# A change to a kernel

A Trainium2 kernel in raw Bass. Each change is traced through the code before it is run; then its result is given, and at the end why.

## The inputs

From the reference program:

~~~python
kernel_name = 'mk_flamingo_gated_d4_seqx_r4_e1ae16'
~~~

The reference program's inputs, by name, type and shape:

~~~text
x: float32 [8, 256, 256]
ctx_1024: float32 [8, 77, 256]
mask_BxS2_bf1: bool [8, 77]
g_xattn: float32 [4]
g_ffn: float32 [4]
L0_xattn_fm_w: float32 [16, 16]
L0_xattn_fm_b: float32 [16]
L0_xattn_fc_w: float32 [256, 512]
L0_xattn_fc_b: float32 [256]
L0_ffn_weight: float32 [256, 256]
L1_xattn_Wq: float32 [256, 256]
L1_xattn_bq: float32 [256]
L1_xattn_Wk: float32 [256, 256]
L1_xattn_bk: float32 [256]
L1_xattn_Wv: float32 [256, 256]
L1_xattn_bv: float32 [256]
L1_ffn_W1: float32 [1024, 256]
L1_ffn_b1: float32 [1024]
L1_ffn_W2: float32 [256, 1024]
L1_ffn_b2: float32 [256]
L2_xattn_wq_w: float32 [256, 256]
L2_xattn_wq_b: float32 [256]
L2_xattn_wk_w: float32 [256, 256]
L2_xattn_wk_b: float32 [256]
L2_xattn_wv_w: float32 [256, 256]
L2_xattn_wv_b: float32 [256]
L2_xattn_wo_w: float32 [256, 256]
L2_xattn_wo_b: float32 [256]
L2_ffn_router_w: float32 [8, 256]
L2_ffn_w1: float32 [8, 256, 1024]
L2_ffn_w2: float32 [8, 1024, 256]
L3_xattn_W1: float32 [256, 256]
L3_xattn_b1: float32 [256]
L3_xattn_W2: float32 [256, 256]
L3_xattn_b2: float32 [256]
L3_xattn_gamma: float32 [256]
L3_xattn_beta: float32 [256]
L3_ffn_weights: float32 [256, 256]
L3_ffn_scale: float32 [256]
L3_ffn_bias: float32 [256]
~~~

## The kernel

This version passes the check below. Parts that the changes do not touch are left out, as marked.

~~~python
B, S, D = 8, 256, 256
P = 128
CH = D // P
TT = B * S // P
TB = S // P
KEYS = 77
NK = B * KEYS
HALF = NK // 2
HEADS = 16
HG = 4
GR = HEADS // HG
GK = HG * KEYS
# ... lines 13 to 24 left out
def build(nc, a, out, phases=8):
# ... lines 26 to 34 left out
    with ctx:
# ... lines 36 to 47 left out
            def past(self, n):
                return n + (self.base + 1)
# ... lines 50 to 73 left out
        x = sb("x", [P, TT, D])
        xkeep = sb("xkeep", [P, TT, D])
# ... lines 76 to 151 left out
        st_a, mv_a, rs_a = ([sb(f"{n}_a{i}", [P, TB, w]) for i in range(2)] for n, w in (("st", 6), ("mv", 2), ("rs", 1)))
# ... lines 153 to 155 left out
        nm_l, nm_a, nm_b, nm_e = ([sb(f"nm_{n}{i}", [P, TB]) for i in range(2)] for n in "labe")
# ... lines 157 to 180 left out
        topv = sb("topv", [P, TT, 2])
        topi = sb("topi", [P, TT, 2])
        lower = sb("lower", [P, P])
        iota = sb("iota", [P, P + 4 * TT + MT])
        rown = sb("rown", [P, MT], i32)
        dest = sb("dest", [P, MT], i32)
        gate2 = sb("gate2", [P, TT, 2])
# ... lines 188 to 193 left out
        got = experts[:, 0:2 * TT * D].rearrange("p (b k t d) -> p b k t d", b=B, k=2, t=TB)
# ... lines 195 to 199 left out
        spots = ptall[:, 0:2 * TT * MT].bitcast(bf16).rearrange("p (q i j) -> p q i j", i=2, j=MT)
        here = ptall[:, 2 * TT * MT:3 * TT * MT].bitcast(bf16).rearrange("p (q j) -> p q j", j=MT)
# ... lines 202 to 208 left out
        xs_d = nc.dram_tensor("expert_in", [TT * P, D], f32).ap()
        yt_d = nc.dram_tensor("token_out", [3 * B * S + MT * P, D], f32).ap()
        L = (0, 3, 4)
        SC = B * GR
# ... lines 213 to 226 left out
        stat = shared("stat", {0: B, 4: TT, 5: B})
# ... lines 228 to 231 left out
        done = shared("done", {0: B, 3: TT, 4: TT})
        dve = shared("dve", {4: TT})
        prep_p = {n: counted(f"prep_p{n}") for n in (0,)}
        prep_a = {n: counted(f"prep_a{n}") for n in (0, 4)}
        prep_v = {n: counted(f"prep_v{n}") for n in (0, 1, 3, 4)}
# ... lines 237 to 255 left out
        f_p = shared("f_p", {0: B, 4: TT})
# ... lines 257 to 288 left out
        acs, ar, an, at1, ak, aq, aqc = (sem(n) for n in ("acs", "ar", "an", "at1", "ak", "aq", "aqc"))
        asp, ab, ae, atp, apt, av, ad = (sem(n) for n in ("asp", "ab", "ae", "atp", "apt", "av", "ad"))
        gc, gr, gn, gm, gs, gbi, gqm, gq2 = (sem(n) for n in ("gc", "gr", "gn", "gm", "gs", "gbi", "gqm", "gq2"))
        gf, gk, gh, ghb, gge, ghm = (sem(n) for n in ("gf", "gk", "gh", "ghb", "gge", "ghm"))
        ghs, ghq, ghz, ght, ghc, go = (sem(n) for n in ("ghs", "ghq", "ghz", "ght", "ghc", "go"))
        c7, r7, n7, t7, k7, sc7, sb7, e7 = fc, fr, fn, ft, fk, asp, ab, ae
        tp7, pt7, pv7, dv7, xa7, ra7, za7, te7 = atp, apt, av, ad, acs, ar, an, at1
# ... lines 296 to 315 left out
        N4 = SC
# ... lines 317 to 327 left out
        def _(sp):
# ... lines 329 to 356 left out
            if phases >= 6:
# ... lines 358 to 363 left out
                sp.wait_ge(done[3].sem, done[3].past(TT))
# ... lines 365 to 368 left out
                sp.wait_ge(done[4].sem, done[4].past(TT))
# ... lines 370 to 396 left out
        def _(gp):
# ... lines 398 to 401 left out
            def post_scale(b, eps, means, scale, shift, ready, taken, out, base=0):
                p = b % 2
                gp.wait_ge(ready, base + b + 1)
                if b >= 2:
                    gp.wait_ge(taken, base + b - 1)
                n = own_p.mark(nc.gpsimd.tensor_scalar(scale[p][:, :, 0], means[p][:, :, 1], eps, None, ALU.add))
                gp.wait_ge(own_p.sem, n)
                n = own_p.mark(nc.gpsimd.tensor_tensor(scale[p][:, :, 0], scale[p][:, :, 0], mhalf[:, :], ALU.pow))
                gp.wait_ge(own_p.sem, n)
                for t in range(TB):
                    ins = nc.gpsimd.tensor_scalar(shift[p][:, t:t + 1], means[p][:, t, 0:1], scale[p][:, t, :], -1.0,
                                                  ALU.mult, ALU.mult)
                ins.then_inc(out, 1)
            def lx_scale(b):
                post_scale(b, 1e-5, mv_e, rs_e, nm_e, stat[0].sem, nrm[0].sem, rstd[0].sem, stat[0].past(0))
            def lx_keys(b):
                p = b % 2
                if b == 0:
                    gp.wait_ge(prep_a[0].sem, prep_a[0].past(8))
# ... lines 421 to 452 left out
            def mid_scales(b):
                big, fac = sm[:, :, 0, b], sm[:, :, 1, b]
                gp.wait_ge(gm, b + 1)
                n = own_p.mark(nc.gpsimd.tensor_scalar(fac, big, EPS_Q, 1.0 / QB, ALU.max, ALU.mult))
                nc.gpsimd.tensor_scalar(big, big, EPS_Q, wstat[:, 4:5], ALU.max, ALU.mult)
                gp.wait_ge(own_p.sem, n)
                nc.gpsimd.tensor_tensor(fac, fac, mone[:, :], ALU.pow).then_inc(gs, 1)
            def mid_bias(b):
                gp.wait_ge(gn, b + 1)
                nc.gpsimd.tensor_tensor(rows2(b), rows2(b), b2bc.unsqueeze(1).broadcast_to([P, TB, D]), ALU.add
                                        ).then_inc(gbi, 1)
            def mid_hidden(b, t):
                big, fac = sm[:, t, 2, b:b + 1], sm[:, t, 3, b:b + 1]
                gp.wait_ge(ghm, TB * b + t + 1)
                n = own_p.mark(nc.gpsimd.tensor_scalar(fac, big, EPS_Q, 1.0 / QB, ALU.max, ALU.mult))
                nc.gpsimd.tensor_scalar(big, big, EPS_Q, wstat[:, 5:6], ALU.max, ALU.mult)
                gp.wait_ge(own_p.sem, n)
                nc.gpsimd.tensor_tensor(fac, fac, mone[:, 0:1], ALU.pow).then_inc(ghs, 1)
            gp.wait_ge(pv_p[0].sem, pv_p[0].past(SC))
            for h in range(2):
                nc.gpsimd.memset(pair2[:, :, :, h, :, 16 - 16 * h:32 - 16 * h].rearrange("p b c h e -> p (b c) h e"),
                                 0.0).then_inc(z2_s, 1)
            gp.wait_ge(s_setp.sem, s_setp.past(3))
            if phases >= 4:
                def top_scale(q):
                    for p in range(2):
                        gp.wait_ge(stat[4].sem, stat[4].past(4 * q + 2 * p + 2))
                        if q:
                            gp.wait_ge(nrm[4].sem, nrm[4].past(2 * q - 1 + p))
                        else:
                            gp.wait_ge(fn, B)
                        n = own_p.mark(nc.gpsimd.tensor_scalar(rs_l[p][:, :, 0], mv[p][:, :, 1], 1e-5, None, ALU.add))
                        gp.wait_ge(own_p.sem, n)
                        n = own_p.mark(nc.gpsimd.tensor_tensor(rs_l[p][:, :, 0], rs_l[p][:, :, 0], mhalf[:, :], ALU.pow))
                        gp.wait_ge(own_p.sem, n)
                        for t in range(TB):
                            ins = nc.gpsimd.tensor_scalar(nm_l[p][:, t:t + 1], mv[p][:, t, 0:1], rs_l[p][:, t, :], -1.0,
                                                          ALU.mult, ALU.mult)
                        ins.then_inc(rstd[4].sem, 1)
                def l5_scale(b):
                    p = b % 2
                    gp.wait_ge(stat[5].sem, stat[5].past(b + 1))
                    if b >= 2:
                        gp.wait_ge(keep_s.sem, keep_s.past(b - 1))
                    n = own_p.mark(nc.gpsimd.tensor_scalar(rs_b[p][:, :, 0], mv_b[p][:, :, 1], 1e-5, None, ALU.add))
# ... lines 498 to 504 left out
                def top_pads(u):
                    return nc.gpsimd.memset(topv8[u][:, :, KEYS:PADDED], BIG)
# ... lines 507 to 512 left out
                def top_shift(i):
# ... lines 514 to 518 left out
                    if i + 2 < N4:
                        top_pads(u)
                def top_keys(q, p, c):
                    if q:
                        gp.wait_ge(sc_p[4].sem, sc_p[4].past(ITEMS * q - 5 + 4 * c + p))
                    if q == 1 and c == 0:
                        gp.wait_ge(done[3].sem, done[3].past(TT))
                    d2 = top_kb(q, p)[:, 2 * c:2 * c + 2, :].rearrange("p g (h k) -> p (g h) k", h=HG)
                    at = (2 * q + p) * KEYS
                    src = k2[:, c, at:at + KEYS].unsqueeze(1).broadcast_to([P, 8, KEYS])
                    sel = hsel[:, 4:12].unsqueeze(2).broadcast_to([P, 8, KEYS])
                    nc.gpsimd.tensor_tensor(d2, src, sel, ALU.mult).then_inc(kb_s[4].sem, 1)
                def top_bias(q, p):
                    gp.wait_ge(nrm[4].sem, nrm[4].past(2 * q + p + 1))
                    two = x[:, 4 * q + 2 * p:4 * q + 2 * p + 2, :]
                    nc.gpsimd.tensor_tensor(two, two, gb[:, 1:2, :].broadcast_to([P, TB, D]), ALU.add
                                            ).then_inc(xb_s[4].sem, 1)
                def top_norm(i):
                    u = i % 2
                    gp.wait_ge(rc_s, i + 1)
                    pv = flat(pr[u])
                    nc.gpsimd.tensor_tensor(pv, pv, rden[u][:, :].unsqueeze(2).broadcast_to([P, TB * HG, KEYS]),
                                            ALU.mult).then_inc(nm_s, 1)
                for k in range(B + 11):
                    if k < B:
                        post_scale(k, 1e-5, mv, rs_l, nm_l, fc, fn, fr)
                    if 0 <= k - 6 < B:
# ... lines 546 to 558 stand in the diff
                            top_pads(u)
                        top_scale(0)
                    if k in (16, 17):
                        if k == 16:
# ... lines 563 to 568 stand in the diff
                    if 1 <= k < N4 + 1:
                        top_shift(k - 1)
                    if k >= 2:
                        top_norm(k - 2)
                    q, j = k // ITEMS, k % ITEMS
                    if k + 1 < N4:
                        top_mask(k + 1)
                    if k < N4 and j in (4, 5):
                        top_bias(q, j - 4)
                    if q + 1 < PAIRS:
                        if j == 0:
                            top_scale(q + 1)
                        if j in (2, 3, 6, 7):
                            top_keys(q + 1, j % 2, j // 4)
                    if k == N4:
                        l5_scale(0)
# ... lines 585 to 587 left out
            if phases >= 6:
                gp.wait_ge(inv_h, 1)
                nc.gpsimd.tensor_tensor(spots[:, :, 1, :], here, iota[:, P + 2 * TT:P + 4 * TT].unsqueeze(2)
                                        .broadcast_to([P, 2 * TT, MT]), ALU.mult).then_inc(inv_q, 1)
# ... lines 592 to 622 left out
            for k in range(B + 5):
                if k < B:
                    post_scale(k, 1e-5, mv, rs_l, nm_l, c7, n7, r7, B)
                if 0 <= k - 5 < B:
                    post_scale(k - 5, 1e-5, mv_e, rs_e, nm_e, c8, n8, r8, B)
                if 0 <= k - 4 < B:
                    post_scale(k - 4, 1e-6, mv_b, rs_b, nm_b, yb7, zb7, rb7, B)
                if 0 <= k - 3 < B:
                    post_scaled(k - 3)
                if 0 <= k - 2 < B:
                    post_scale(k - 2, 1e-6, mv_a, rs_a, nm_a, xa7, za7, ra7, B)
# ... lines 634 to 638 left out
        def _(ac):
# ... lines 640 to 651 left out
            for j in range(2 * GR):
                ac.wait_ge(prep_p[0].sem, prep_p[0].past(j + 1))
                nc.scalar.activation(kall[:, j // 2, (j % 2) * HALF:(j % 2 + 1) * HALF], bank(j)[:, 0:HALF], ACT.Exp,
                                     bias=cols[:, 0:1]).then_inc(prep_a[0].sem, 1)
# ... lines 656 to 739 left out
            def mid_norm_a(b):
                p = b % 2
                ac.wait_ge(ar, b + 1)
                if b >= 2:
                    ac.wait_ge(at1, b - 1)
                post_norm(xna[p], rows2(b), rs_a[p], nm_a[p]).then_inc(an, 1)
# ... lines 746 to 800 left out
            def mid_hidden_t(b, t):
                ac.wait_ge(ght, TB * b + t + 1)
                if b:
                    ac.wait_ge(go, TB * b + t - 1)
# ... lines 805 to 809 left out
            def mid_keys2(j):
# ... lines 811 to 813 left out
                nc.scalar.activation(k2[:, j // 2, (j % 2) * HALF:(j % 2 + 1) * HALF], bank(6)[:, 0:HALF],
                                     ACT.Identity, bias=cols[:, 7 + j // 2:8 + j // 2]).then_inc(prep_a[4].sem, 1)
            if phases >= 4:
                def top_norm(q, p):
                    ac.wait_ge(rstd[4].sem, rstd[4].past(2 * q + p + 1))
                    if q:
                        ac.wait_ge(xtp[4].sem, xtp[4].past(2 * q - 1 + p))
                    else:
                        ac.wait_ge(ft, B)
                    for t in range(TB):
                        ins = nc.scalar.activation(xn[p][:, t, :], x[:, 4 * q + 2 * p + t, :], ACT.Identity,
                                                   bias=nm_l[p][:, t:t + 1], scale=rs_l[p][:, t, :])
                    ins.then_inc(nrm[4].sem, 1)
                def l5_norm(b):
                    p = b % 2
                    ac.wait_ge(rstd[5].sem, rstd[5].past(b + 1))
                    if b >= B // 2:
                        ac.wait_ge(f_p[4].sem, f_p[4].past(TT))
                    post_norm(xkeep[:, TB * b:TB * b + TB, :], rows2(b), rs_b[p], nm_b[p]).then_inc(keep_s.sem, 1)
                def l5_turned(b):
                    ac.wait_ge(xtp[5].sem, xtp[5].past(b + 1))
                    if b >= 2:
                        ac.wait_ge(lg_p.sem, lg_p.past(b - 1))
                    copy(xnT[b % 2][:, :, :].rearrange("p c s -> p (c s)"), bank(2)).then_inc(xts[5].sem, 1)
                def top_turned(q):
                    for p in range(2):
                        ac.wait_ge(xtp[4].sem, xtp[4].past(2 * q + p + 1))
                        if q:
                            ac.wait_ge(q_p[4].sem, q_p[4].past(2 * q - 1 + p))
                        else:
                            ac.wait_ge(fm, B)
                        copy(xnT[p][:, :, :].rearrange("p c s -> p (c s)"), bank((4 if q else 2) + p)).then_inc(xts[4].sem, 1)
                def top_queries(q, p):
                    ac.wait_ge(q_p[4].sem, q_p[4].past(2 * q + p + 1))
                    if q == 0:
                        ac.wait_ge(asp, B)
                    elif q == 1:
                        ac.wait_ge(done[3].sem, done[3].past(TT))
                    for m in range(CH):
                        src = bank((4 if q else 2) + p)[:, m * S:(m + 1) * S]
                        nc.scalar.activation(top_wk(q, p, m), src, ACT.Identity,
                                             bias=cols[:, 12 + m:13 + m], scale=-0.25).then_inc(q_s[4].sem, 1)
                def top_scores(i):
                    u = i % 2
                    ac.wait_ge(sc_p[4].sem, sc_p[4].past(i + 1))
                    if i < 2:
                        ac.wait_ge(ad, B)
                    if i >= 2:
                        ac.wait_ge(s_ab.sem, s_ab.past(i - 1))
                    nc.scalar.activation(topv8[u][:, :, 0:KEYS].rearrange("p (t h) k -> p t h k", t=TB),
                                         ps[u][:, :, 0:GK].rearrange("p t (h k) -> p t h k", h=HG),
                                         ACT.Copy).then_inc(sc_r[4].sem, 1)
                def top_abs(i):
# ... lines 867 to 873 stand in the diff
                def top_exp(i, half):
                    u = i % 2
                    b = 2 * (i // ITEMS) + u
                    if half == 0:
                        ac.wait_ge(s_ab.sem, s_ab.past(i + 1))
                        if i >= 2:
                            ac.wait_ge(nm_s, i - 1)
                    for j in range(4 * half, 4 * half + 4):
                        row = flat(pr[u])[:, j, :]
                        ins = nc.scalar.activation(row, row, ACT.Exp, scale=mcol[:, b:b + 1], accum_out=ssum[u][:, j:j + 1])
                    if half:
                        ins.then_inc(ex_s[4].sem, 1)
                def top_turned_probs(i):
                    ac.wait_ge(pt_p[4].sem, pt_p[4].past(i + 1))
                    if i >= 2:
                        ac.wait_ge(pv_p[4].sem, pv_p[4].past(i - 1))
# ... lines 890 to 897 left out
                for k in range(B + 12):
# ... lines 899 to 915 left out
                        mid_norm_f(k)
                    if 0 <= k - 6 < B:
                        mid_norm_g(k - 6)
                    if 0 <= k - 11 < B:
                        mid_magic(k - 11, 1)
                    if 0 <= k - 4 < B:
                        mid_exp(k - 4)
                    if 0 <= k - 10 < B:
                        mid_gelu(k - 10, 0)
                    if 0 <= k - 9 < B:
                        mid_turned_g(k - 9)
                    if 0 <= k - 2 < B:
                        mid_norm_a(k - 2)
                    if 0 <= k - 4 < B:
                        mid_probs(k - 4)
                    if 0 <= k - 11 < B:
# ... lines 932 to 947 stand in the diff
                        top_abs(k - 1)
                    q, j = (k - 1) // ITEMS + 1, (k - 1) % ITEMS
                    if k >= 3 and (k - 3) // 2 % 2:
                        top_out(k - 3)
                    if k + 1 < N4:
                        top_scores(k + 1)
                    if 1 <= k < N4 + 1:
                        top_exp(k - 1, 0)
                    if k and q < PAIRS:
                        if j == 3:
                            top_turned(q)
                        if j in (4, 5):
                            top_queries(q, j - 4)
                    if 1 <= k < N4 + 1:
                        top_exp(k - 1, 1)
                    if 2 <= k < N4 + 2:
                        top_turned_probs(k - 2)
                    if k // ITEMS + 1 < PAIRS and k % ITEMS in (1, 2):
                        top_norm(k // ITEMS + 1, k % ITEMS - 1)
                    if k == N4:
# ... lines 968 to 1029 left out
            def post_norma(b):
                p = b % 2
                ac.wait_ge(ra7, B + b + 1)
                post_norm(xa[p], xa[p], rs_a[p], nm_a[p]).then_inc(za7, 1)
# ... lines 1034 to 1075 left out
        def _(ve):
# ... lines 1077 to 1099 left out
            for b in range(B):
                ve.wait_ge(prep_p[0].sem, prep_p[0].past(8 + b + 1))
                nc.vector.tensor_copy(v0[:, b, :, :], bank(b)[0:KEYS, :].rearrange("p (h e) -> p h e", h=HEADS)
                                      ).then_inc(prep_v[0].sem, 1)
# ... lines 1104 to 1128 left out
            def lx_sum(b):
                ve.wait_ge(xb_s[0].sem, xb_s[0].past(b + 1))
                ve.wait_ge(f_p[0].sem, f_p[0].past(b + 1))
                nc.vector.scalar_tensor_tensor(rows2(b), bank(0).rearrange("p (t d) -> p t d", t=TB), gates[:, 0:1],
                                               rows2(b), ALU.mult, ALU.add).then_inc(done[0].sem, 1)
            def mid_signs():
                c1 = Chain(ve, prep_v[1])
# ... lines 1136 to 1142 left out
            c3 = Chain(ve, prep_v[3])
            staged = ((stage1, tern1), (stage2, tern2))
            def mid_ternary(j):
# ... lines 1146 to 1152 left out
                elif j == 2:
# ... lines 1154 to 1191 left out
            def mid_stats_f(b):
                ve.wait_ge(done[0].sem, done[0].past(b + 1))
# ... lines 1194 to 1198 left out
            def mid_stats_a(b):
                ve.wait_ge(fd, b + 1)
                post_stats(b, rows2(b), st_a, mv_a, ar, acs)
# ... lines 1202 to 1219 left out
            def mid_sum_a(b):
# ... lines 1221 to 1228 left out
                ins.then_inc(ad, 1)
            def mid_stats_g(b):
                ve.wait_ge(ad, b + 1)
# ... lines 1232 to 1260 left out
            def mid_sum_g(b, t):
                ve.wait_ge(go, TB * b + t + 1)
                ve.wait_ge(gbi, b + 1)
                row = x[:, TB * b + t, :]
                nc.vector.scalar_tensor_tensor(row, bank(7)[:, 0:D], sm[:, t, 2, b:b + 1], row, ALU.mult, ALU.add
                                               ).then_inc(done[3].sem, 1)
            for k in range(B + 4):
                if 2 <= k < B:
                    lx_stats(k)
                if 0 <= k - 3 < B:
                    lx_soft(k - 3, 1)
                    lx_total(k - 3, 0)
                    lx_soft(k - 3, 2)
                    lx_total(k - 3, 1)
                    lx_soft(k - 3, 3)
                    lx_total(k - 3, 2)
                    lx_total(k - 3, 3)
                if 0 <= k - 2 < B:
                    lx_soft(k - 2, 0)
                if k - 4 == B - 1:
                    mid_stats_f(0)
                    mid_ternary(0)
                    mid_signs()
                if 0 <= k - 4 < B:
                    lx_sum(k - 4)
            if phases >= 4:
                def top_stats(q):
                    ve.wait_ge(done[3].sem, done[3].past(4 * q + 4))
                    if q == 0:
                        ve.wait_ge(fr, B)
                    for p in range(2):
                        for t in range(TB):
                            nc.vector.bn_stats(st[p][:, t, :], x[:, 4 * q + 2 * p + t, :]).then_inc(dve[4].sem, 1)
                    if q:
                        ve.wait_ge(rstd[4].sem, rstd[4].past(2 * q))
                    for p in range(2):
                        for t in range(TB):
                            ve.wait_ge(dve[4].sem, dve[4].past(4 * q + 2 * p + t + 1))
                            nc.vector.bn_aggr(mv[p][:, t, :], st[p][:, t, :]).then_inc(stat[4].sem, 1)
                def top_sums(i):
                    ve.wait_ge(ex_s[4].sem, ex_s[4].past(i + 1))
                    nc.vector.reciprocal(rden[i % 2][:, :], ssum[i % 2][:, :]).then_inc(rc_s, 1)
                def drop_least(i):
                    u, base = i % 2, 6 * i
                    d = [topv8[u][:, j, :] for j in range(8)]
                    ve.wait_ge(mk_s, i + 1)
                    ve.wait_ge(sc_d.sem, sc_d.past(max(i - 1, 0)))
                    nc.vector.tensor_reduce(mx[u][:, :], topv8[u][:, :, 0:KEYS], AX.X, ALU.min)
                    if i >= 2:
                        top_sums(i - 2)
                    for half in range(2):
                        for j in range(4 * half, 4 * half + 4):
                            ins = nc.vector.max(m8[u][:, j, :], d[j])
                        ins.then_inc(tk_r.sem, 1)
                    for half in range(2):
                        ve.wait_ge(tk_r.sem, tk_r.past(base + half + 1))
                        for j in range(4 * half, 4 * half + 4):
                            ins = nc.vector.match_replace(d[j], m8[u][:, j, :], d[j], -BIG)
                        ins.then_inc(tk_r.sem, 1)
                    for half in range(2):
                        ve.wait_ge(tk_r.sem, tk_r.past(base + half + 3))
                        for j in range(4 * half, 4 * half + 4):
                            ins = nc.vector.max(m8b[u][:, j, :], d[j])
                        ins.then_inc(tk_r.sem, 1)
                    for half in range(2):
                        ve.wait_ge(tk_r.sem, tk_r.past(base + half + 5))
                        for j in range(4 * half, 4 * half + 4):
                            ins = nc.vector.match_replace(d[j], m8b[u][:, j, :], d[j], -BIG)
                    ins.then_inc(tk_s.sem, 1)
                def top_last(p):
# ... lines 1331 to 1333 left out
                    nc.vector.scalar_tensor_tensor(two, bank(p).rearrange("p (t d) -> p t d", t=TB), gates[:, 2:3], two,
                                                   ALU.mult, ALU.add).then_inc(done[4].sem, 2)
                def l5_stats(b):
                    p = b % 2
                    ve.wait_ge(done[4].sem, done[4].past(TB * b + TB))
# ... lines 1339 to 1364 left out
                def top_residual(q, m, k):
# ... lines 1366 to 1369 left out
                    nc.vector.scalar_tensor_tensor(row, src, gates[:, 2:3], row, ALU.mult, ALU.add).then_inc(done[4].sem, 1)
                def top_masks():
                    ve.wait_ge(s_w[4], 5 * 16)
                    c4 = Chain(ve, prep_v[4])
# ... lines 1374 to 1378 left out
                for k in range(B + 13):
# ... lines 1380 to 1389 left out
                    if 0 <= k - 5 < B:
                        mid_over(k - 5)
                    if 0 <= k - 11 < B:
                        mid_scaled(k - 11, 1)
                        mid_largest(k - 11, 0)
                    if 0 <= k - 12 < B:
                        mid_hidden_ints(k - 12, 1)
                    if 0 <= k - 6 < B:
                        mid_stats_g(k - 6)
                    if 0 <= k - 2 < B:
                        mid_stats_a(k - 2)
                    if 0 <= k - 8 < B:
                        mid_ints(k - 8)
                    if 0 <= k - 2 < 4:
                        mid_values1(k - 2)
                    if 0 <= k - 11 < B:
# ... lines 1406 to 1411 stand in the diff
                        mid_scaled(k - 10, 0)
                    if 0 <= k - 4 < B:
                        mid_soft(k - 4)
                    if 0 <= k - 11 < B:
# ... lines 1416 to 1430 stand in the diff
                            l5_stats(b)
                    if k % ITEMS == ITEMS - 1 and k // ITEMS + 2 < PAIRS:
                        top_stats(k // ITEMS + 2)
                    if k in top_parts:
                        top_residual(top_parts[k] // 4, top_parts[k] % 4, k)
                for b in range(2, 5):
                    l5_stats(b)
                for p in range(2):
                    top_last(p)
            if phases >= 5:
                for b in range(B):
                    if b + 5 < B:
                        l5_stats(b + 5)
                    l5_take(b)
                    if b:
                        l5_keep(b - 1)
# ... lines 1447 to 1451 left out
                c5.link(nc.vector.tensor_tensor(oh3, iota[:, 0:E].unsqueeze(1).broadcast_to([P, 2 * TT, E]),
                                                topi[:, :, :].rearrange("p t k -> p (t k)").unsqueeze(2)
                                                .broadcast_to([P, 2 * TT, E]), ALU.is_equal))
# ... lines 1455 to 1483 left out
                c5.link(nc.vector.tensor_tensor(cumo.rearrange("p (t n) -> p t n", t=TT),
                                                cum.rearrange("p (t n) -> p t n", t=TT),
                                                off.unsqueeze(1).broadcast_to([P, TT, 16]), ALU.add))
# ... lines 1487 to 1492 left out
                nc.vector.tensor_tensor(here, iota[:, 0:MT].unsqueeze(1).broadcast_to([P, 2 * TT, MT]),
                                        rr.unsqueeze(2).broadcast_to([P, 2 * TT, MT]), ALU.is_equal).then_inc(inv_h, 1)
# ... lines 1495 to 1534 left out
                c5.link(nc.vector.tensor_tensor(v3, v2, iota[:, P + 4 * TT:P + 4 * TT + MT], ALU.mult))
# ... lines 1536 to 1617 left out
            def post_statsa(b):
                ve.wait_ge(dv7, B + b + 1)
                post_stats(b, xa[b % 2], st_a, mv_a, ra7, xa7, B)
# ... lines 1621 to 1674 left out
        def _(pe):
# ... lines 1676 to 1690 left out
            pe.wait_ge(prep_a[0].sem, prep_a[0].past(8))
# ... lines 1692 to 1703 left out
            def lx_flip(b):
# ... lines 1705 to 1707 left out
                else:
                    pe.wait_ge(prep_v[0].sem, prep_v[0].past(1))
                if b > 2:
                    pe.wait_ge(done[0].sem, done[0].past(b - 2))
                flip(bank(0), xna[b % 2]).then_inc(xtp[0].sem, 1)
            def lx_queries(b):
# ... lines 1714 to 1717 left out
                else:
                    pe.wait_ge(prep_v[0].sem, prep_v[0].past(8))
# ... lines 1720 to 1759 left out
            def lx_final(b):
                pe.wait_ge(ot_s[0].sem, ot_s[0].past(GR * (b + 1)))
                pe.wait_ge(xts[0].sem, xts[0].past(min(b + 3, B)))
                if b:
                    pe.wait_ge(done[0].sem, done[0].past(b))
# ... lines 1765 to 1811 left out
            def mid_keys2(j):
                m, h = j // 2, j % 2
                if j:
                    pe.wait_ge(prep_a[4].sem, prep_a[4].past(j))
# ... lines 1816 to 1835 left out
            def mid_total(k):
                pe.wait_ge(prep_v[3].sem, prep_v[3].past(k + 1))
# ... lines 1838 to 1841 left out
            def mid_flip_f(b, k):
                pe.wait_ge(fn, b + 1)
                if b == 0:
                    pe.wait_ge(done[0].sem, done[0].past(B))
# ... lines 1846 to 1849 left out
            def mid_signs(b, k):
# ... lines 1851 to 1853 left out
                if b == 0:
                    pe.wait_ge(prep_v[1].sem, prep_v[1].past(2))
# ... lines 1856 to 1860 left out
            def mid_flip_a(b, k):
                pe.wait_ge(an, b + 1)
# ... lines 1863 to 1892 left out
            def mid_values(b):
                pe.wait_ge(apt, b + 1)
                if b:
                    pe.wait_ge(ad, b)
                else:
                    pe.wait_ge(v1s, 4)
                    pe.wait_ge(prep_v[3].sem, prep_v[3].past(4))
# ... lines 1900 to 1914 left out
            def mid_first(b, t):
# ... lines 1916 to 1919 left out
                else:
                    pe.wait_ge(k1s, 4)
                    pe.wait_ge(v1s, 4)
                    pe.wait_ge(prep_v[3].sem, prep_v[3].past(TERN))
# ... lines 1924 to 1928 left out
            def mid_flip_h(b, t):
# ... lines 1930 to 1933 left out
                else:
                    pe.wait_ge(prep_a[4].sem, prep_a[4].past(4))
                tb = bank(6).bitcast(bf16)
                for j in range(FF // P):
                    ins = nc.tensor.transpose(tb[:, j * P:(j + 1) * P], hq[t][:, j * P:(j + 1) * P], identb[:, :])
                ins.then_inc(ght, 1)
            def mid_second(b, t):
                i = TB * b + t
                pe.wait_ge(ghc, i + 1)
                if i:
                    pe.wait_ge(done[3].sem, done[3].past(i))
                else:
                    pe.wait_ge(v2_s, B)
                for j in range(FF // P):
                    ins = nc.tensor.matmul(bank(7)[:, 0:D], hT[t][:, j * P:(j + 1) * P], tern2[:, j, :], start=j == 0,
                                           stop=j == FF // P - 1)
                ins.then_inc(go, 1)
            for n, k in ((2, 3), (4, 5)):
                pe.wait_ge(s_w[n], k * 16)
            if phases >= 4:
                def top_turn(q):
                    if q == 0:
                        pe.wait_ge(apt, B)
                        pe.wait_ge(ad, B)
                    for p in range(2):
                        pe.wait_ge(nrm[4].sem, nrm[4].past(2 * q + p + 1))
                        for c in range(CH):
                            for t in range(TB):
                                ins = nc.tensor.transpose(bank((4 if q else 2) + p)[:, c * S + t * P:c * S + (t + 1) * P],
                                                          xn[p][:, t, c * P:(c + 1) * P], ident[:, :])
                        ins.then_inc(xtp[4].sem, 1)
                def top_queries(q, p):
                    pe.wait_ge(xts[4].sem, xts[4].past(2 * q + p + 1))
                    for m in range(CH):
                        for c in range(CH):
                            ins = nc.tensor.matmul(bank((4 if q else 2) + p)[:, m * S:(m + 1) * S], w2q[:, c, m * P:(m + 1) * P],
                                                   xnT[p][:, c, :], start=c == 0, stop=c == CH - 1)
                    ins.then_inc(q_p[4].sem, 1)
                def top_scores(i):
                    q, j, u = i // ITEMS, i % ITEMS, i % 2
                    if j < 2:
                        pe.wait_ge(q_s[4].sem, q_s[4].past(4 * q + 2 * u + 2))
                    if j % 4 < 2:
                        pe.wait_ge(kb_s[4].sem, kb_s[4].past(4 * q + j // 2 + u + 1))
                    if i >= 2:
                        pe.wait_ge(sc_r[4].sem, sc_r[4].past(i - 1))
                    if i - 3 in top_parts:
                        pe.wait_ge(done[4].sem, done[4].past(top_parts[i - 3] + 1))
                    if i == 0:
                        pe.wait_ge(gk, B)
                        pe.wait_ge(aqc, B)
                        pe.wait_ge(fd, B)
                    for t in range(TB):
                        ins = nc.tensor.matmul(ps[u][:, t, 0:GK], top_wk(q, u, j // 4)[:, t * P:(t + 1) * P],
                                               top_kb(q, u)[:, j // 2, :], start=True, stop=True)
                    ins.then_inc(sc_p[4].sem, 1)
                def top_probs(i):
# ... lines 1991 to 1995 left out
                    elif q < PAIRS and j in (4, 5):
# ... lines 1997 to 2013 left out
                def l5_flip(b):
                    pe.wait_ge(keep_s.sem, keep_s.past(b + 1))
                    if b == 0:
                        pe.wait_ge(sc_r[4].sem, sc_r[4].past(N4))
                        pe.wait_ge(done[4].sem, done[4].past(4 * (PAIRS - 1)))
# ... lines 2019 to 2030 left out
                def top_final(q, m, k):
                    p, t = m // 2, m % 2
                    pe.wait_ge(oc_s, ITEMS // 2 * q + p + 3)
                    pe.wait_ge(sc_r[4].sem, sc_r[4].past(min(k + 2, N4)))
                    if q == PAIRS - 1:
                        pe.wait_ge(done[4].sem, done[4].past(4 * q))
# ... lines 2037 to 2044 left out
                for k in range(B + 13):
# ... lines 2046 to 2058 left out
                        mid_flip_f(k - 1, k)
                    if 0 <= k - 12 < B:
                        mid_flip_h(k - 12, 0)
                    if 0 <= k - 5 < B:
                        mid_flip_p(k - 5)
                    if 0 <= k - 2 < 4:
                        mid_values1(k - 2)
                    if 0 <= k - 4 < B:
                        mid_queries(k - 4, k)
                    if 0 <= k - 5 < B:
                        mid_values2(k - 5)
                    if 0 <= k - 13 < B:
                        mid_second(k - 13, 1)
                    if 0 <= k - 10 < B:
                        mid_first(k - 10, 0)
                    if 0 <= k - 1 < 2:
# ... lines 2075 to 2094 stand in the diff
                for k in range(N4 + 4):
                    q, j = k // ITEMS, k % ITEMS
                    if k + 2 < N4:
                        top_scores(k + 2)
                    if k in top_parts:
                        top_final(top_parts[k] // 4, top_parts[k] % 4, k)
                    if 2 <= k < N4 + 2:
                        top_probs(k - 2)
                        if k == N4 + 1:
                            l5_flip(0)
                        top_values(k - 2)
                    if q + 1 < PAIRS:
                        if j == 3:
                            top_turn(q + 1)
                        if j in (4, 5):
                            top_queries(q + 1, j - 4)
                    if k >= N4 + 2:
                        for m in range(2 * (k - N4 - 2), 2 * (k - N4 - 1)):
# ... lines 2113 to 2330 left out
~~~

## The check

Each version is built for the chip and then run in the instruction-level simulator with its race detector on. The run must end, and the outputs must be finite and agree with the reference within bounds. A version can fail by a data race, a semaphore race, a deadlock, NaN or inf, wrong values, a read of memory that it has not written, or a refusal by the build. The simulator fills memory that was never written with NaN and refuses most reads of bytes that still belong to an earlier tile. The race detector takes semaphore waits and drains, with what follows from them, as order. Queue order serves between TensorE's matmuls and transposes, except in the row-tile case below; on another engine it does not order a compute instruction's write after an earlier compute instruction's read, whatever the distance. It also counts as data races, when nothing orders them, two engines on one PSUM bank and 32-partition quadrant, reads included; two matmuls from different row tiles of one tiling mode into one bank and quadrant; and two Pool instructions in which different Q7 cores both read or both write the same 16 partitions, the cores being counted from each operand's start partition. A wait on an engine's compute instruction covers its earlier compute instructions. Most reads of SBUF or PSUM bytes last written under another tensor's name are refused, padding included.

## Change 1, to the kernel above

~~~diff
--- before.py
+++ after.py
@@ -546,13 +546,6 @@
                         post_scale(k - 6, 1e-5, mv_b, rs_b, nm_b, gc, gn, gr)
                     if 0 <= k - 11 < B:
                         mid_hidden(k - 11, 1)
-                    if 0 <= k - 2 < B:
-                        post_scale(k - 2, 1e-5, mv_a, rs_a, nm_a, acs, an, ar)
-                    if 0 <= k - 6 < B:
-                        mid_bias(k - 6)
-                        mid_scales(k - 6)
-                    if 0 <= k - 10 < B:
-                        mid_hidden(k - 10, 0)
                     if k == 15:
                         gp.wait_ge(ad, B)
                         for u in range(2):
@@ -563,6 +556,13 @@
                             gp.wait_ge(prep_a[4].sem, prep_a[4].past(4))
                         for p in range(2):
                             top_keys(0, p, k - 16)
+                    if 0 <= k - 2 < B:
+                        post_scale(k - 2, 1e-5, mv_a, rs_a, nm_a, acs, an, ar)
+                    if 0 <= k - 6 < B:
+                        mid_bias(k - 6)
+                        mid_scales(k - 6)
+                    if 0 <= k - 10 < B:
+                        mid_hidden(k - 10, 0)
                 gp.wait_ge(prep_v[4].sem, prep_v[4].past(5))
                 top_mask(0)
                 for k in range(N4 + 2):
@@ -867,7 +867,7 @@
                     u = i % 2
                     ac.wait_ge(sc_d.sem, sc_d.past(i + 1))
                     if i == 0:
-                        ac.wait_ge(done[3].sem, done[3].past(TT))
+                        ac.wait_ge(go, TT)
                     if i >= 2:
                         ac.wait_ge(pt_p[4].sem, pt_p[4].past(i - 1))
                     nc.scalar.activation(flat(pr[u]), topv8[u][:, :, 0:KEYS], ACT.Abs).then_inc(s_ab.sem, 1)
@@ -932,16 +932,14 @@
                         mid_hidden_t(k - 11, 0)
                     if 0 <= k - 10 < B:
                         mid_gelu(k - 10, 1)
-                    if k == 16:
-                        for p in range(2):
-                            top_norm(0, p)
+                    if k in (15, 16):
+                        top_norm(0, k - 15)
                     if k == 17:
                         top_turned(0)
                     if k == 18:
                         ac.wait_ge(prep_v[4].sem, prep_v[4].past(5))
                         for p in range(2):
                             top_queries(0, p)
-                    if k == 19:
                         top_scores(0)
                 for k in range(N4 + 3):
                     if 1 <= k < N4 + 1:
@@ -1406,6 +1404,8 @@
                         mid_largest(k - 11, 1)
                     if 0 <= k - 5 < B:
                         mid_values2(k - 5)
+                    if k == B + 12:
+                        drop_least(0)
                     if 0 <= k - 13 < B:
                         mid_sum_g(k - 13, 1)
                     if 0 <= k - 10 < B:
@@ -1416,15 +1416,15 @@
                         mid_hidden_ints(k - 11, 0)
                     if 0 <= k - 12 < B:
                         mid_sum_g(k - 12, 0)
-                    if k == 15:
+                    if k == 14:
                         top_stats(0)
-                    if k == 16:
+                    if k == 17:
                         top_masks()
                 top_stats(1)
                 for k in range(N4 + 2):
-                    if k < N4:
+                    if 1 <= k < N4:
                         drop_least(k)
-                    else:
+                    elif k:
                         top_sums(k - 2)
                     if k == N4:
                         for b in range(2):
@@ -2075,20 +2075,19 @@
                         mid_total(k - 1)
                     if 0 <= k - 12 < B:
                         mid_flip_h(k - 12, 1)
+                        if k == B + 11:
+                            pe.wait_ge(prep_v[4].sem, prep_v[4].past(5))
+                            top_scores(0)
                         mid_second(k - 12, 0)
                     if 0 <= k - 3 < B:
                         mid_flip_a(k - 3, k)
                     if 0 <= k - 4 < B:
                         mid_scores(k - 4)
-                    if k == 17:
+                    if k == 16:
                         top_turn(0)
-                    if k == 18:
-                        for p in range(2):
-                            top_queries(0, p)
-                    if k == 19:
-                        pe.wait_ge(prep_v[4].sem, prep_v[4].past(5))
-                        top_scores(0)
-                        top_scores(1)
+                    if k in (17, 18):
+                        top_queries(0, k - 17)
+                top_scores(1)
                 pe.wait_ge(done[3].sem, done[3].past(TT))
                 pe.wait_ge(v2_s, B)
                 pe.wait_ge(z2_s, 2)
~~~

### Trace

**Step 1. The hunks.**
- Pool, mid loop: `post_scale(k - 2…)`, `mid_bias`, `mid_scales` and `mid_hidden(k - 10, 0)` move below the k==15 block (wait on `ad`, `top_pads`, `top_scale(0)`) and the k in (16, 17) block (`top_keys`). Touches `topv8` pads, `rs_l`, `nm_l`, `top_kb(0, p)`, `rstd[4]`, `kb_s[4]`.
- Activation `top_abs`: at i == 0 the wait is `go >= TT` instead of `done[3]`; guards `pr[0]`.
- Activation loop: `top_norm(0, 0)` at k=15, `top_norm(0, 1)` at k=16 (both were at 16); `top_scores(0)` from k=19 to the end of k=18. Touches `xn`, `nrm[4]`, `topv8[0]`, `sc_r[4]`.
- Vector loop: `drop_least(0)` at k=20 before `mid_sum_g(7, 1)`; `top_stats(0)` from k=15 to 14; `top_masks` from 16 to 17.
- Vector top loop: `drop_least` starts at 1, and k=0 does nothing.
- PE loop: `top_scores(0)` inside k=19 before `mid_second(7, 0)`; `top_turn(0)` from k=17 to 16; `top_queries(0, p)` at 17 and 18; `top_scores(1)` after the loop. Touches banks 2 and 3, `ps`, `xtp[4]`, `q_p[4]`, `sc_p[4]`.

**Step 2. Does `top_scale(0)` on Pool at k=15 get its input?** It waits on `stat[4]` for 2 and then 4. Those come from `top_stats(0)` on Vector, now at the end of k=14, which waits `done[3].past(4)`. The `mid_sum_g` calls run (0,0) at k=12, (0,1) and (1,0) at k=13, (1,1) and (2,0) at k=14. The fourth increment therefore precedes `top_stats(0)` in the Vector queue, and rows 0 to 3 of `x` are covered by the wait. Pool at k=15 has already passed `mid_hidden(4, 1)`, whose `gp.wait_ge(ghm, TB * b + t + 1)` asks for 10, from `mid_largest(4, 1)` at Vector k=15, later than k=14. No circular wait arises here.

**Step 3. Do the Pool blocks that sank lower lose anything?** At k=15 only `mid_hidden(5, 0)` is live among them, since k-6=9 and k-2=13 are out of range. It feeds `mid_magic` later and waits on `ghm >= 11`. Placing it after `top_scale(0)` adds only a dependence on Vector k=14. `top_keys(0, p, 0)` at k=16 now runs before `mid_hidden(6, 0)`. Where `top_kb(0, p)` lives is left out, so whether an earlier tenant was ordered by that wait cannot be told. No finding rests on it.

**Step 4. Activation and PE around `top_norm` and `top_turn`: can PE at k=16 get past `top_turn(0)`?** The PE side is

`pe.wait_ge(nrm[4].sem, nrm[4].past(2 * q + p + 1))`

so with q=0 it needs one increment for p=0 and two for p=1. Only Activation's `top_norm` produces them: `ins.then_inc(nrm[4].sem, 1)`.

First increment: `top_norm(0, 0)` at Activation k=15. Ahead of it in that trip stands `mid_hidden_t(k - 11, 0)` = `mid_hidden_t(4, 0)`, with

`ac.wait_ge(ght, TB * b + t + 1)`

TB = 256 // 128 = 2, so it needs ght >= 9. It also needs `go >= 7` by `TB * b + t - 1`. On PE, `ght` rises by one per `mid_flip_h`, called as `mid_flip_h(k - 12, 0)` and `mid_flip_h(k - 12, 1)`. After PE k=15 (b up to 3) the count is 8. At PE k=16 `mid_flip_h(4, 0)` makes 9, early in the trip and before `top_turn(0)`. The first increment can arrive.

Second increment: `top_norm(0, 1)` at Activation k=16. Ahead of it in the same trip is `mid_hidden_t(5, 0)`, which needs ght >= 2*5 + 0 + 1 = 11. At PE k=16 the calls are `mid_flip_h(4, 0)` (9) and `mid_flip_h(4, 1)` (10), and nothing further. The eleventh is `mid_flip_h(5, 0)`, with k - 12 = 5, so PE k=17.

PE reaches k=17 only after `top_turn(0)` at k=16. Its p=1 pass waits for the second `nrm[4]` increment, which sits behind Activation's wait for ght >= 11.

**Step 5. Testing the cycle for a way out.** Is there another source of `ght`? The printed calls give 2 × 8 = 16 increments, and `mid_hidden_t(7, 1)` waits for 2*7 + 1 + 1 = 16, so the count is exactly used and no spare increment exists. Could `top_norm(0, 1)` issue before `mid_hidden_t(5, 0)`? The hunk's context puts `mid_hidden_t(k - 11, 0)` and `mid_gelu(k - 10, 1)` above `if k in (15, 16):`, and the Trainium skill calls the ScalarE queue strict FIFO. Could PE start `mid_flip_h(5, 0)` early? The skill says TensorE's reordering only pulls LDWEIGHTS ahead, while MATMULs stay in program order; a PE transpose is a MATMUL in transpose mode, so it stays behind the blocked `top_turn`.

In the old placement Activation at k=16 did both `top_norm` calls and PE ran `top_turn(0)` at k=17, after `mid_flip_h(5, 0)` had raised `ght` to 11. Only the PE move to 16 closes the loop:
- PE k=16, `top_turn(0)`, p=1: holds for `nrm[4]` number 2.
- Activation k=16, `mid_hidden_t(5, 0)`: holds for `ght` 11, from PE k=17.

No timing changes this.

**Step 6. The remaining places, briefly.** `top_abs` with `go >= TT`: the last `go` is the sixteenth, from `mid_second(7, 1)`, so PE's reads of `hT` would be finished; `pr`'s placement is left out. `drop_least(0)` at Vector k=20 needs `mk_s` from Pool's `top_mask(0)`, after Pool's loop, whose final `mid_hidden(7, 1)` needs Vector k=18; no second cycle shows among the printed lines. PE `top_scores(0)` at k=19 needs `prep_v[4]` from Vector k=17 and `q_s[4]` from Activation k=18. The latter follows `mid_hidden_t(7, 0)`, which needs ght 15 from `mid_flip_h(7, 0)`, earlier in PE k=19. That would work if it were reached. `top_scores(1)` still keeps its own `q_s` and `kb_s` waits.

**Step 7. Weighing.** The cycle of steps 4 and 5 rests entirely on printed lines and occurs on every schedule. The possible alias races of steps 3 and 6 depend on unseen placements and are not shown. The forecast is a hang: PE and Activation waiting on each other in their k=16 trips.

Verdict before the run: it deadlocks (chance of passing: 3 in 100).

### Result

The version deadlocked.

~~~text
DeadlockException: Deadlock detected!
simulate(): machine quiescent with 25 timeline(s) still parked — deadlock:
  core 0 I-10881: parked on SemWait { wait: SyncWait { sync_type: semaphore, id: 121, ant_name: Some("nrm"), wait_mode: sem_ge_imm, wait_value: Some(11), wait_reg: None }, receive_overhead_ns: 29 }
  core 0 I-2554: parked on SemWait { wait: SyncWait { sync_type: semaphore, id: 226, ant_name: Some("gf"), wait_mode: sem_ge_imm, wait_value: Some(8), wait_reg: None }, receive_overhead_ns: 4 }
  core 0 I-4814: parked on SemWait { wait: SyncWait { sync_type: semaphore, id: 228, ant_name: Some("gh"), wait_mode: sem_ge_imm, wait_value: Some(14), wait_reg: None }, receive_overhead_ns: 11 }
  core 0 I-658: parked on SemWait { wait: SyncWait { sync_type: semaphore, id: 231, ant_name: Some("ghm"), wait_mode: sem_ge_imm, wait_value: Some(13), wait_reg: None }, receive_overhead_ns: 35 }
[cut]
~~~

## Trying a fix

Step 4's cycle: `nrm` 11 is PE's `top_turn(0)` asking likely for `past(2)`; `ghm` 13 is Pool's `mid_hidden(6, 0)`; `gf` 8 and `gh` 14 likely hold Activation and Vector for PE's k=17. The list is cut. `top_queries(0, 0)` at k=17 repeats the slip.

~~~diff
--- before.py
+++ after.py
@@ -2084,8 +2084,9 @@
                     if 0 <= k - 4 < B:
                         mid_scores(k - 4)
-                    if k == 16:
+                    if k == 17:
                         top_turn(0)
-                    if k in (17, 18):
-                        top_queries(0, k - 17)
+                    if k == 18:
+                        for p in range(2):
+                            top_queries(0, p)
                 top_scores(1)
                 pe.wait_ge(done[3].sem, done[3].past(TT))
~~~

At k=17 PE has issued `mid_flip_h(5, 0)`, so Activation can finish k=16. At k=18 `mid_flip_h(6, 0)` gives `ght` 13, so `top_turned(0)` can precede both query calls; `q_s[4]` then reaches 2 for PE's `top_scores(0)` at k=19. No new access is added. The hang may have hidden a race over `pr[0]`, `top_kb` or `ps`, whose placements are left out; a pass remains likelier. Chance of passing: 77 in 100.

The patched version passed the check.

The pass confirms that `top_turn(0)` at k=17 and both `top_queries(0, p)` at k=18 together end the hang; neither move was tested alone, and the patched version was not run on a chip. It cures the fault but gives up the PE queue's earlier turn and first query. The owners of `gf` and `gh` were guessed, since the lines that wait for and raise them are left out. Moving `top_norm(0, 1)` to Activation's k=15 alone, untried, would leave the wait of `top_queries(0, 0)` at PE k=17 in a cycle.

## Why change 1 failed

A wait may not stand in an in-order queue ahead of the instruction that its own producer waits for. The rule comes from the code's waits, with the skill's in-order MATMULs and strict-FIFO ScalarE.

Before the change, `top_turn(0)` stood behind `mid_flip_h(5, 0)`, and the first `top_queries` behind `mid_flip_h(6, 0)`, so PE had issued those flips before it waited for Activation. A chip would hang too (not run).

The trace in hindsight. The forecast was right. Steps 4 and 5 decided it, and their counts hold when recounted. Step 6's "no second cycle shows among the printed lines" is false if it is read for the whole change and not for `drop_least(0)` alone. `top_queries(0, 0)` at PE k=17 waits for `top_turned(0)` in Activation's k=17 trip, which follows `mid_hidden_t(6, 0)` and its `ght` 13. That count comes from `mid_flip_h(6, 0)` at PE k=18, so a second cycle stood behind the first.

Activation likely stopped at an earlier wait of its k=16 trip, which the trace did not weigh because those lines are left out; the `ght` wait would block it next. Step 3's and step 6's buffer placements rest on left-out lines. The patched version keeps the sunk Pool blocks, `go` in `top_abs` and the early `drop_least(0)`, and the simulator reported no fault in them.

To carry over. When a consumer's wait moves earlier in a software-pipelined loop, list the waits that precede its producer in the producer's queue, and check that every increment they need from the consumer's engine, directly or through another engine, comes from an instruction ahead of the moved wait.
